# A change to a kernel

A Trainium2 kernel in raw Bass. Each change is traced through the code before it is run; then its result is given, and at the end why.

## The inputs

From the reference program:

~~~python
kernel_name = 'mk_gnn_ffn_d1_gnn_r8_1ae234'
~~~

The reference program's inputs, by name, type and shape:

~~~text
x: float32 [6250, 512]
src: int32 [100000]
dst: int32 [100000]
edge_attr_8: float32 [100000, 8]
L0_gnn_Wq: float32 [512, 512]
L0_gnn_bq: float32 [512]
L0_gnn_Wk: float32 [512, 512]
L0_gnn_bk: float32 [512]
L0_gnn_Wv: float32 [512, 512]
L0_gnn_bv: float32 [512]
L0_gnn_Wo: float32 [512, 512]
L0_gnn_bo: float32 [512]
L0_ffn_Wa: float32 [3, 160, 160]
L0_ffn_ba: float32 [3, 160]
L0_ffn_Ws: float32 [3, 160, 160]
L0_ffn_bs: float32 [3, 160]
~~~

## The kernel

This version passes the check below. Parts that the changes do not touch are left out, as marked.

~~~python
import concourse.bass as bass
from concourse import mybir
from contextlib import ExitStack
class Program:
    def __init__(self, nc, ctx):
        self.nc, self.ctx = nc, ctx
        self.queues = {e: [] for e in ("sync", "gpsimd", "scalar", "vector", "tensor")}
        self.sems, self.counts = {}, {}
    def token(self, stream, n):
        if stream not in self.sems:
            self.sems[stream] = self.ctx.enter_context(self.nc.semaphore("s_" + stream))
            self.counts[stream] = 0
        self.counts[stream] += n
        return (stream, self.counts[stream])
    def op(self, eng, stream, fn, *waits):
        tok = self.token(stream, 1)
        self.queues[eng].append((fn, waits, stream, 1))
        return tok
    def dma(self, eng, stream, fn, *waits):
        tok = self.token(stream, 16)
        self.queues[eng].append((fn, waits, stream, 16))
        return tok
    def plain(self, eng, fn, *waits):
        self.queues[eng].append((fn, waits, None, 0))
    def emit(self, name, eng):
# ... lines 26 to 32 left out
        for fn, waits, stream, n in self.queues[name]:
            need = {}
# ... lines 35 to 43 left out
            if stream is not None:
                ins.then_inc(self.sems[stream], n)
def build(nc, x, src, dst, attr, wq, bq, wk, bk, wv, bv, wo, bo, waT, ba, wsT, bs, out):
    f32, i32 = mybir.dt.float32, mybir.dt.int32
    bf16, u16 = mybir.dt.bfloat16, mybir.dt.uint16
    ALU, ACT, AX = mybir.AluOpType, mybir.ActivationFunctionType, mybir.AxisListType
    N, E, D, H = 6250, 100000, 512, 8
    W = 49
    TS = 782
    T = 832
    NB = T // 16
    REC = 10
# ... lines 56 to 59 left out
    with ctx:
        P = Program(nc, ctx)
        op, dma = P.op, P.dma
        def sb(name, shape, dt):
            return ctx.enter_context(nc.sbuf_tensor(name, shape, dt))
        def dram(name, shape, dt):
            return nc.dram_tensor(name, shape, dt, kind="Internal").ap()
# ... lines 67 to 69 left out
        recd = dram("rec_scratch", (128 * T, REC), f32)
        loTd = dram("lo_rows", (TS * 128,), bf16)
        srcTd = dram("src_rows", (TS * 128,), u16)
        loSd = dram("lo_sorted", (T * 128,), bf16)
        sfd = dram("seg_flags", (T * 128,), bf16)
        widd = dram("tile_window", (896,), i32)
        R1 = sb("R1", [128, W * YW], f32)
        R2 = sb("R2", [128, T * REC], f32)
        R3 = sb("R3", [128, TS * REC], f32)
        rowR = sb("rowR", [128, 2, 2048], bf16)
        ident = sb("ident", [128, 128], f32)
        iotaF = sb("iotaF", [128, 128], f32)
# ... lines 82 to 91 stand in the diff
        PS = ctx.enter_context(nc.psum_tensor("banks", [128, 8 * 512], f32))
        BK = [PS[:, 512 * i:512 * i + 512] for i in range(8)]
        def carve(base, start=0):
            at = [start]
            def take(n, dt=f32):
                words = n if dt in (f32, i32) else (n + 1) // 2
                v = base[:, at[0]:at[0] + words]
                at[0] += words
                assert at[0] <= base.shape[1], (base.name, at[0])
                return v if dt == f32 else v.bitcast(dt)
            return take
        a = carve(R1)
        iotaI = a(128).bitcast(i32)
        pI = a(1).bitcast(i32)
# ... lines 106 to 109 left out
        W3 = [a(2048).rearrange("p (c n) -> p c n", c=4) for _ in range(3)]
        Bs = a(1536, bf16)
        ar = carve(R2)
# ... lines 113 to 117 left out
        c_iota = op("vector", "cv", lambda e: e.tensor_copy(iotaF[:, :], iotaI), k1)
        c_pidx = op("vector", "cv", lambda e: e.tensor_copy(pidx[:, :], pI), k2)
        c_id = op("vector", "cv", lambda e: e.tensor_scalar(ident[:, :], iotaF[:, :], pidx[:, 0:1], None, ALU.is_equal), c_pidx)
        c_low = op("vector", "cv", lambda e: e.tensor_scalar(low, iotaF[:, :], pidx[:, 0:1], None, ALU.is_lt))
        c_upp = op("vector", "cv", lambda e: e.tensor_scalar(upp, iotaF[:, :], pidx[:, 0:1], None, ALU.is_gt))
        c_onesf = op("vector", "cv", lambda e: e.memset(onesf, 1.0))
        c_ones = op("vector", "cv", lambda e: e.memset(ones[:, :], 1.0))
        c_np = op("vector", "cv", lambda e: e.tensor_scalar(npidx[:, :], pidx[:, 0:1], -1.0, None, ALU.mult), c_pidx)
        c_one1 = op("vector", "cv", lambda e: e.memset(one1[:, :], 1.0))
        def split_bias(tag, parts, bf, br, bt, dst3, wait):
            n = 512 * len(parts)
            ld = [dma("sync", tag + "l", lambda e, i=i, b_=b_: e.dma_start(bf[0:1, 512 * i:512 * i + 512], b_.rearrange("(a n) -> a n", a=1)), wait)
                  for i, b_ in enumerate(parts)]
            u = op("vector", tag, lambda e: e.tensor_copy(bt[0:1, 0, 0:n], bf[0:1, 0:n]), ld)
            u = op("vector", tag, lambda e: e.tensor_tensor(br[0:1, 0:n], bf[0:1, 0:n], bt[0:1, 0, 0:n], ALU.subtract), u)
            u = op("vector", tag, lambda e: e.tensor_copy(bt[0:1, 1, 0:n], br[0:1, 0:n]), u)
# ... lines 134 to 147 stand in the diff
        def2 = R2[:, :].rearrange("p (t r) -> p t r", r=REC)
        z1 = op("vector", "v", lambda e: e.memset(srcI[:, TAIL:TS], 8191))
# ... lines 150 to 165 stand in the diff
        r4 = op("vector", "v", lambda e: e.tensor_scalar(tI, srcI, 7, None, ALU.logical_shift_right))
# ... lines 167 to 172 stand in the diff
        stu = a(7 * 128, u16).rearrange("p (c n) -> p c n", c=7)
        for c in range(7):
            n = min(128, TS - 128 * c)
            m1 = op("tensor", "tr", lambda e, c=c, n=n: e.transpose(BK[c % 2][0:n, 0:128], loF[:, 128 * c:128 * c + n], ident[:, :]), r6, c_id,
                    tr[-2] if c >= 2 else None)
            m2 = op("tensor", "tr", lambda e, c=c, n=n: e.transpose(BK[c % 2][0:n, 128:256], srcF[:, 128 * c:128 * c + n], ident[:, :]), r3)
            v1 = op("vector", "v", lambda e, c=c, n=n: e.tensor_copy(stl[0:n, c, :], BK[c % 2][0:n, 0:128]), m1, m2)
            v2 = op("vector", "v", lambda e, c=c, n=n: e.tensor_copy(stu[0:n, c, :], BK[c % 2][0:n, 128:256]), m2)
            tr.append(v2)
        t_rows = []
        for st, dd in ((stl, loTd), (stu, srcTd)):
            t_rows.append(dma("sync", "rw", lambda e, st=st, dd=dd: e.dma_start(dd[0:768 * 128].rearrange("(c p n) -> p c n", p=128, n=128), st[:, 0:6, :]), tr[-1]))
            t_rows.append(dma("sync", "rw", lambda e, st=st, dd=dd: e.dma_start(dd[768 * 128:TS * 128].rearrange("(p n) -> p n", n=128), st[0:14, 6, :]), tr[-1]))
        a2 = carve(R1, 6144 + 4 + 512 + 768 + 6 * TS + 2 * 448)
        Abf = [a2(8 * 128, bf16).rearrange("p (t n) -> p t n", n=128) for _ in range(2)]
        Bbf = [a2(8 * W, bf16).rearrange("p (t n) -> p t n", n=W) for _ in range(3)]
        AT = [a2(8 * 128).rearrange("p (t n) -> p t n", n=128) for _ in range(2)]
        Cs = [a2(W * 9).rearrange("p (n t) -> p n t", t=9) for _ in range(3)]
        keep9 = a2(W * 9).rearrange("p (n t) -> p n t", t=9)
        GB = a2(8 * W).rearrange("p (t n) -> p t n", n=W)
# ... lines 193 to 199 stand in the diff
        stg = [a2(512) for _ in range(3)]
        rowsS = [ar(1024, u16) for _ in range(3)]
        rowsL = [rowR[:, 0, 0:1024], rowR[:, 0, 1024:2048], rowR[:, 1, 0:1024]]
        NCH = (TS + 7) // 8
# ... lines 204 to 222 stand in the diff
        mv = small[:, 12:16].rearrange("p (a n) -> p a n", a=2)
        rs = small[:, 16:20].rearrange("p (a n) -> p a n", a=2)
        xl, xTt, pj, stv, lnd = {}, {}, {}, {}, {}
        stored = {}
        OUTS = (Qd, Kd, Vd)
        def load_x(w):
            n = rows_of[w]
            xl[w] = dma("sync", f"x{w % 3}", lambda e: e.dma_start(xin[w % 3][0:n, :], x[128 * w:128 * w + n, :]), xTt.get((w - 3, "T")), r1)
        def ln_stats(w, xt, n, wait, tag, slot):
            b1 = op("vector", tag, lambda e: e.bn_stats(st6[0:n, slot, :], xt), wait)
            b2 = op("vector", tag, lambda e: e.bn_aggr(mv[0:n, slot, :], st6[0:n, slot, :]), b1)
            b3 = op("vector", tag, lambda e: e.tensor_scalar(rs[0:n, slot, 0:1], mv[0:n, slot, 1:2], 1e-5, None, ALU.add), b2)
# ... lines 235 to 237 left out
        def proj_ln(w):
            n, xt = rows_of[w], xin[w % 3]
            b5 = ln_stats(w, xt[0:n, :], n, xl[w], "ln", w % 2)
            lnd[w] = op("vector", "ln", lambda e: e.tensor_scalar(xt[0:n, :], xt[0:n, :], mv[0:n, w % 2, 0:1], rs[0:n, w % 2, 0:1],
                        ALU.subtract, ALU.mult), b5)
        def proj_T(w):
            n, xt = rows_of[w], xin[w % 3]
            for c in range(4):
                last = op("tensor", "pt", lambda e, c=c: e.transpose(BK[3][:, 128 * c:128 * c + n], xt[0:n, 128 * c:128 * c + 128],
# ... lines 247 to 250 left out
        def proj_M(w, m):
            n = rows_of[w]
            i = 3 * w + m
            bank = BK[4 + i % 3]
            for c in range(4):
                op("tensor", "pj", lambda e, c=c: e.matmul(bank[0:n, :], xT[w % 2][:, c, 0:n], W3[m][:, c, :], start=(c == 0), stop=False),
                   xTt[w], wl[m], stv.get(i - 3))
            pj[(w, m)] = op("tensor", "pj", lambda e: e.matmul(bank[0:n, :], ones[0:3, 0:n], Bs[0:3, 512 * m:512 * m + 512], start=False, stop=True),
                            c_ones, c_b3)
            stv[i] = op("scalar", "ps", lambda e: e.activation(stg[i % 3][0:n, :], bank[0:n, :], ACT.Copy, scale=0.125 if m == 0 else 1.0),
                        pj[(w, m)], stored.get(i - 3))
            stored[i] = dma("sync", f"st{i % 3}", lambda e: e.dma_start(OUTS[m][128 * w:128 * w + n, :], stg[i % 3][0:n, :]), stv[i])
# ... lines 263 to 265 left out
                     lambda w=w: proj_M(w, 0), lambda w=w: proj_M(w, 1), lambda w=w: proj_M(w, 2)]
        at_unit = [0]
        def next_unit():
            if at_unit[0] < len(proj):
                proj[at_unit[0]]()
                at_unit[0] += 1
        for w in range(3):
            load_x(w)
# ... lines 274 to 280 stand in the diff
            hist.append(last)
            if c % 3 == 2:
                next_unit()
        sHt = a2(W)
        sC = a2(W)
        sTi = a2(W).bitcast(i32)
        sTf = a2(W)
        sInc = a2(W)
        z0 = a2(W)
        q1 = op("vector", "v", lambda e: e.tensor_copy(sHt, BK[0][:, 0:W]), hist[-1])
        q0 = op("vector", "v", lambda e: e.memset(z0, 0.0))
        m1 = op("tensor", "hb", lambda e: e.matmul(BK[1][:, 0:W], upp, sHt, start=True, stop=True), q1, c_upp)
        m2 = op("tensor", "hb", lambda e: e.matmul(BK[1][:, 64:64 + W], onesf, sHt, start=True, stop=True), q1, c_onesf)
        q2 = op("vector", "v", lambda e: e.tensor_scalar(sC, BK[1][:, 64:64 + W], 127.0, None, ALU.add), m2)
# ... lines 295 to 297 left out
        q6 = op("vector", "v", lambda e: e.tensor_tensor_scan(sInc, z0, sTf, 0.0, ALU.add, ALU.add), q5, q0)
        q7 = op("vector", "v", lambda e: e.tensor_tensor(sC, sInc, sTf, ALU.subtract), q6)
        t_base = op("vector", "v", lambda e: e.scalar_tensor_tensor(Cs[2][:, :, 8], sC, 128.0, BK[1][:, 0:W], ALU.mult, ALU.add), q7, m1)
        k9 = op("vector", "v", lambda e: e.memset(keep9, 1.0))
        k9 = op("vector", "v", lambda e: e.memset(keep9[:, :, 0:1], 0.0), k9)
        wI = a2(7).bitcast(i32)
# ... lines 304 to 313 left out
        rowt, gsum, rk, scat, ATt, Gt, Ht, Cst = {}, {}, {}, {}, {}, {}, {}, {}
        abt = {}
        HB = (0, 7)
# ... lines 317 to 334 left out
        def s_scan(c):
            n = chn[c]
            bank = BK[HB[c % 2]][:, 0:W * 9]
# ... lines 338 to 341 left out
            Cst[c] = op("vector", "cs", lambda e: e.tensor_tensor_scan(Cs[c % 3].rearrange("p n t -> p (n t)"), keep9.rearrange("p n t -> p (n t)"), bank, 0.0,
                        ALU.mult, ALU.add), v, k9, Gt.get(c - 3))
        def s_g(c):
            for j in range(chn[c]):
                Gt[c] = op("tensor", "sg", lambda e, j=j: e.matmul(BK[1 + c % 2][:, j * W:(j + 1) * W], AT[c % 2][:, j, :], Cs[c % 3][:, :, j], start=True, stop=True),
                           ATt[c], Cst[c], gsum.get(c - 2), q11)
        scr_free = [None, None]
        def s_rank(c, j):
            t = 8 * c + j
            rk[c] = scr_free[j % 2] = op("vector", "rk", lambda e: e.scalar_tensor_tensor(scr[j % 2], rowsS[c % 3][:, 128 * j:128 * j + 128], srcF[:, t:t + 1], low,
                       ALU.is_equal, ALU.mult, accum_out=rank[:, c % 2, j:j + 1]), rowt[c][1], c_low, gsum.get((c - 2, "u")), scr_free[j % 2])
        def s_place(c):
            n, k = chn[c], c % 2
            pf, pi, af, bf_, av = sm[0][:, 0:n], sm[1].bitcast(i32)[:, 0:n], sm[2][:, 0:n], sm[3][:, 0:n], sm[4][:, 0:n]
            last = lambda: gsum[(c, "z")]
            def step(fn, *w):
                def f():
                    gsum[(c, "z")] = op("vector", "sv", fn, gsum.get((c, "z")), *w)
                return f
            def gb():
                gsum[(c, "z")] = op("vector", "sv", lambda e: e.tensor_tensor(GB[:, 0:n, :], BK[1 + k][:, 0:n * W].rearrange("p (t n) -> p t n", n=W),
                                    Bbf[c % 3][:, 0:n, :], ALU.mult), Gt[c], gsum.get(c - 1))
            def red():
                gsum[c] = gsum[(c, "z")] = op("vector", "sv", lambda e: e.tensor_reduce(psel[:, k, 0:n], GB[:, 0:n, :], AX.X, ALU.add), gsum[(c, "z")])
# ... lines 366 to 372 stand in the diff
                        recd, bass.IndirectOffsetOnAxis(ap=ridx[:, c % 4, j:j + 1], axis=0), rec[:, t, :], None,
                        bounds_check=128 * T - 1, oob_is_err=False), u7, r1, r2, r6, t_def)
            return [gb, red, u1, step(lambda e: e.tensor_copy(pi, pf)),
                    step(lambda e: e.tensor_scalar(pi, pi, 7, None, ALU.logical_shift_right)),
                    step(lambda e: e.tensor_copy(af, pi)),
                    step(lambda e: e.scalar_tensor_tensor(bf_, af, -128.0, pf, ALU.mult, ALU.add)),
                    step(lambda e: e.tensor_tensor(av, af, inv[:, 8 * c:8 * c + n], ALU.add), r7), fin]
        s_rows(0)
# ... lines 381 to 388 left out
        for c in range(NCH):
            if c + 2 < NCH:
                s_rows(c + 2)
                s_ab(c + 2)
            if c + 1 < NCH:
# ... lines 394 to 396 left out
            if c + 1 < NCH:
                s_g(c + 1)
            steps = s_place(c)
            for j in range(max(len(steps), 8)):
                if j < len(steps):
                    steps[j]()
                if c + 1 < NCH and j < chn[c + 1]:
                    s_rank(c + 1, j)
            if c % 4 < 3:
                next_unit()
        while at_unit[0] < len(proj):
# ... lines 408 to 418 stand in the diff
        recS = R2[:, :].rearrange("p (b t r) -> p b t r", t=16, r=REC)
        s1 = op("vector", "v", lambda e: e.tensor_copy(loS[:, :], R2[:, :].rearrange("p (t r) -> p t r", r=REC)[:, :, 8]), t_rec)
        s2 = op("vector", "v", lambda e: e.tensor_copy(dstS[:, :], R2[:, :].rearrange("p (t r) -> p t r", r=REC)[:, :, 9].bitcast(i32)))
        s3 = op("scalar", "a", lambda e: e.copy(L.rearrange("p b h t -> p b t h"), recS[:, :, :, 0:8]), t_rec, scat_all)
        s4 = op("vector", "v", lambda e: e.memset(Mall[:, :, :], -BIG))
        loT = R3[:, T * 8:T * 8 + 896].rearrange("p (c n) -> p c n", n=128)
        loTb = small[:, 0:448].bitcast(bf16).rearrange("p (c n) -> p c n", n=128)
        sfb = small[:, 448:896].bitcast(bf16).rearrange("p (c n) -> p c n", n=128)
        en = small[:, 896:1024]
        te = []
        for c in range(7):
            n = min(128, T - 128 * c)
            m1 = op("tensor", "u", lambda e, c=c, n=n: e.transpose(BK[c % 2][0:n, 0:128], loS[:, 128 * c:128 * c + n], ident[:, :]), s1, te[c - 2] if c >= 2 else None,
                    phaseA)
            v1 = op("vector", "u2", lambda e, c=c, n=n: e.tensor_copy(loT[0:n, c, :], BK[c % 2][0:n, 0:128]), m1, s3)
            v2 = op("vector", "u2", lambda e, c=c, n=n: e.tensor_copy(loTb[0:n, c, :], loT[0:n, c, :]), v1)
            v3 = op("vector", "u2", lambda e, c=c, n=n: e.tensor_tensor(sfb[0:n, c, 1:128], loT[0:n, c, 1:128], loT[0:n, c, 0:127], ALU.is_equal), v1)
# ... lines 436 to 467 stand in the diff
            def f(e):
                if st["r"] is None:
                    st["r"] = [e.alloc_register(f"{st['tag']}{j}") for j in range(16)]
                return e.reg_load(st["r"], widr[0:1, 16 * b_:16 * b_ + 16])
            P.plain(st["eng"], f, t_wid)
        def win(e, st, t):
            return e.snap(st["r"][t % 16], min_val=0, max_val=W - 1)
        def in_slots(jobs):
            for _, _, f in sorted(((s_, n_, f) for n_, (s_, f) in enumerate(jobs)), key=lambda z: z[:2]):
                f()
        def rows2(b_, store, tag, wait):
            store[b_] = dma("sync", f"{tag}{b_ % 2}", lambda e: e.dma_start(rowR[:, b_ % 2, :], loSd[2048 * b_:2048 * b_ + 2048]
                            .rearrange("(a n) -> a n", a=1).broadcast_to([128, 2048])), wait)
        def one_hot_T(h_, rtok, store, free):
            b_ = h_ // 2
            o = ohT[h_ % 2]
# ... lines 484 to 495 stand in the diff
        pe1 = regs("tensor", "pw")
        dv1 = regs("vector", "dw")
# ... lines 498 to 511 stand in the diff
        def p1_sf(b_):
            sft[b_] = dma("sync", f"sf{b_ % 2}", lambda e: e.dma_start(sfr[b_ % 2], sfd[2048 * b_:2048 * b_ + 2048].rearrange("(a t n) -> a t n", a=1, n=128)
                          .broadcast_to([8, 16, 128])), t_ss, fet.get((b_ - 2, "s")))
        def p1_t1(b_):
            fet[(b_, "t")] = op("tensor", "lt", lambda e: e.transpose(BK[3][:, 0:128], L[:, b_, :, :].rearrange("p h t -> p (h t)"), ident[:, :]), lb[b_],
                                fet.get(b_ - 1))
        def p1_scan(b_):
            fet[(b_, "s")] = op("vector", "sc", lambda e: e.tensor_tensor_scan(Fs[b_ % 2], sfr[b_ % 2], BK[3][:, 0:128], -BIG, ALU.add, ALU.max),
                                fet[(b_, "t")], sft[b_], fet.get((b_ - 2, "p")))
# ... lines 521 to 531 stand in the diff
            pent[b_] = op("vector", "mu", lambda e: e.tensor_scalar(pen[k], BK[4 + k][:, 0:256].rearrange("p (t n) -> p t n", n=16)[:, :, 8], -1.0, BIG,
                          ALU.add, ALU.mult), mt[16 * b_ + 15], mu.get(16 * b_ - 17))
        def p1_mu(t):
            b_, k, j = t // 16, t // 16 % 2, t % 16
            def f(e):
                mw = Mall[:, bass.ds(win(e, dv1, t), 1), :].rearrange("p a n -> p (a n)")
                return e.scalar_tensor_tensor(mw, BK[4 + k][:, 16 * j:16 * j + 8], pen[k][:, j:j + 1], mw, ALU.add, ALU.max)
            mu[t] = op("vector", "mu", f, pent[b_], mu.get(t - 1), s4)
        rows2(0, rt, "r", [t_ss, ATt[NCH - 1]])
        rows2(1, rt, "r", [t_ss, ATt[NCH - 1]])
        one_hot_T(0, rt, oht, [clr, c_np])
        one_hot_T(1, rt, oht, [clr, c_np])
        for t in range(KR):
            gather_k(t)
        jobs = []
        job = lambda s_, f: jobs.append((s_, f))
        for b_ in range(NB):
            s_ = 16 * b_
            if b_ >= 2:
                job(s_ - 16 - 6.5, lambda b_=b_: rows2(b_, rt, "r", [t_ss, oht[2 * b_ - 3]]))
            job(s_ + 2, lambda b_=b_: p1_sf(b_))
            job(s_ + 18.6, lambda b_=b_: p1_lb(b_))
# ... lines 554 to 569 stand in the diff
            job(t + 2.5, lambda t=t: p1_rd(t))
            if t + KR < T:
                job(t + 1.35, lambda t=t: gather_k(t + KR))
        in_slots(jobs)
        mx_all = mu[T - 1]
# ... lines 575 to 639 stand in the diff
        xr = [d(512) for _ in range(4)]
        yn = [d(512) for _ in range(2)]
        yT = [d(512).rearrange("p (c n) -> p c n", c=4) for _ in range(2)]
        xn = [d(512) for _ in range(4)]
        h1 = [e_(512) for _ in range(3)]
        h2 = [e_(512) for _ in range(3)]
        FT = e_(512)
        W0 = e_(320)
# ... lines 648 to 657 left out
        sc = [e_(160) for _ in range(4)]
        ini = [op("vector", "w", lambda e, t_=t_: e.memset(t_, 0.0), pass2) for t_ in (W1a, W1s, W1b, W2t, b01, b2r)]
        ft0 = op("vector", "w", lambda e: e.memset(FT, 0.0))
        wt = []
        def wload(dst_, src_):
# ... lines 663 to 705 left out
        def f_ln(w):
# ... lines 707 to 720 left out
            v5 = op("vector", "fl", lambda e: e.tensor_copy(fv[:, :, 2:4], xo[0:n, 105:107].rearrange("p (a f) -> p a f", a=1).broadcast_to([n, 2, 2])), v)
            v6 = op("vector", "fl", lambda e: e.tensor_scalar(s[0:n, 112:115], xo[0:n, 0:3], 0.5, None, ALU.is_gt), v)
            xnt[w] = [v4, v5, v6]
        def f_masks(w):
            n, s = rows_of[w], sc[w % 4]
            mk, ad, su = s[0:n, 112:113], s[0:n, 113:114], s[0:n, 114:115]
            u1 = op("vector", "fm", lambda e: e.tensor_tensor(s[0:n, 115:116], mk, ad, ALU.mult), xnt[w])
            u2 = op("vector", "fm", lambda e: e.tensor_tensor(s[0:n, 116:117], mk, su, ALU.mult), u1)
# ... lines 729 to 764 left out
        def f_h2(g):
# ... lines 766 to 768 left out
            m2 = []
# ... lines 770 to 835 left out
        def _(e):
            P.emit("sync", e)
        @block.gpsimd
        def _(e):
            P.emit("gpsimd", e)
        @block.scalar
        def _(e):
            P.emit("scalar", e)
        @block.vector
        def _(e):
            P.emit("vector", e)
        @block.tensor
        def _(e):
# ... lines 849 to 852 left out
def kernel(**inputs):
# ... lines 854 to 859 left out
    for name in _INS:
# ... lines 861 to 865 left out
        args.append(nc.dram_tensor(f"in_{name}_dram", a.shape, _mybir.dt.from_np(a.dtype), kind="ExternalInput").ap())
    for i, (shape, dtype) in enumerate(_OUTS):
        args.append(nc.dram_tensor(f"out_{i}_dram", shape, _mybir.dt.from_np(_np.dtype(dtype)), kind="ExternalOutput").ap())
# ... lines 869 to 871 left out
~~~

## The check

Each version is built for the chip and then run in the instruction-level simulator with its race detector on. The run must end, and the outputs must be finite and agree with the reference within bounds. A version can fail by a data race, a semaphore race, a deadlock, NaN or inf, wrong values, a read of memory that it has not written, or a refusal by the build. The simulator fills memory that was never written with NaN and refuses most reads of bytes that still belong to an earlier tile.

## Change 1, to the kernel above

~~~diff
--- before.py
+++ after.py
@@ -82,10 +82,10 @@
         pidx = sb("pidx", [128, 1], f32)
         loS = sb("loS", [128, T], f32)
         dstS = sb("dstS", [128, T], i32)
-        loEnd = sb("loEnd", [128, T], f32)
+        endP = sb("endP", [128, T], f32)
         widr = sb("widr", [1, T], i32)
         Mall = sb("Mall", [128, W, 8], f32)
-        small = sb("small", [128, 3100], f32)
+        small = sb("small", [128, 3200], f32)
         ones = sb("ones", [3, 128], bf16)
         npidx = sb("npidx", [128, 1], f32)
         one1 = sb("one1", [128, 1], f32)
@@ -134,14 +134,13 @@
             u = op("vector", tag, lambda e: e.tensor_tensor(bf[0:1, 0:n], br[0:1, 0:n], bt[0:1, 1, 0:n], ALU.subtract), u)
             u = op("vector", tag, lambda e: e.tensor_copy(bt[0:1, 2, 0:n], bf[0:1, 0:n]), u)
             return [dma("sync", tag + "s", lambda e, i=i: e.dma_start(dst3[i:i + 1, 0:n], bt[0:1, i, 0:n]), u) for i in range(3)]
-        wl = [dma("sync", f"w{n}", lambda e, n=n, w_=w_: e.dma_start(W3[n], w_.rearrange("(c p) n -> p c n", p=128)))
-              for n, w_ in enumerate((wq, wk, wv))]
         srcI = a(TS).bitcast(i32)
         dstI = a(TS).bitcast(i32)
         tI = a(TS).bitcast(i32)
         srcF = a(TS)
         hiF = a(TS)
         inv = a(TS)
+        nlo0 = loS[:, 0:TS]
         rec = R3[:, :].rearrange("p (t r) -> p t r", r=REC)
         FULL = 127 * TS
         TAIL = E - FULL
@@ -150,16 +149,18 @@
         z2 = op("vector", "v", lambda e: e.memset(dstI[:, TAIL:TS], 0))
         d1 = op("gpsimd", "g", lambda e: e.memset(R2[:, :], 0.0))
         d2 = op("gpsimd", "g", lambda e: e.memset(def2[:, :, 8:9], -1.0), d1)
-        t_def = dma("sync", "def", lambda e: e.dma_start(recd.rearrange("(p t) r -> p (t r)", p=128), R2[:, :]), d2)
         ls = []
         for name, t_, v_ in (("ls", srcI, src), ("ld", dstI, dst)):
             zt = z1 if name == "ls" else z2
             ls.append([dma("sync", name, lambda e, t_=t_, v_=v_: e.dma_start(t_[0:127, :], v_[0:FULL].rearrange("(p t) -> p t", t=TS)), zt),
                        dma("sync", name, lambda e, t_=t_, v_=v_: e.dma_start(t_[127:128, 0:TAIL], v_[FULL:E].rearrange("(p t) -> p t", p=1)), zt)])
+        t_def = dma("sync", "def", lambda e: e.dma_start(recd.rearrange("(p t) r -> p (t r)", p=128), R2[:, :]), d2)
         at8 = R2[:, 0:TS * 8]
         d3 = op("gpsimd", "g", lambda e: e.memset(R2[:, TAIL * 8:TS * 8], 0.0), t_def)
         la = [dma("sync", "la", lambda e: e.dma_start(at8[0:127, :], attr[0:FULL, :].rearrange("(p t) h -> p (t h)", t=TS)), d3, t_def),
               dma("sync", "la", lambda e: e.dma_start(at8[127:128, 0:TAIL * 8], attr[FULL:E, :].rearrange("(p t) h -> p (t h)", p=1)), d3, t_def)]
+        wl = [dma("sync", f"w{n}", lambda e, n=n, w_=w_: e.dma_start(W3[n], w_.rearrange("(c p) n -> p c n", p=128)))
+              for n, w_ in enumerate((wq, wk, wv))]
         r1 = op("scalar", "a", lambda e: e.copy(rec[:, :, 0:8], at8.rearrange("p (t h) -> p t h", h=8)), la)
         r2 = op("vector", "v", lambda e: e.tensor_copy(rec[:, :, 9:10].bitcast(i32), dstI.rearrange("p (t a) -> p t a", a=1)), ls[1])
         r3 = op("vector", "v", lambda e: e.tensor_copy(srcF, srcI), ls[0])
@@ -167,6 +168,7 @@
         r5 = op("vector", "v", lambda e: e.tensor_copy(hiF, tI), r4)
         r6 = op("vector", "v", lambda e: e.scalar_tensor_tensor(rec[:, :, 8:9].rearrange("p t a -> p (t a)"), hiF, -128.0, srcF, ALU.mult, ALU.add), r5)
         r7 = op("vector", "v", lambda e: e.tensor_scalar(inv, hiF, 48.5, 1048576.0, ALU.is_gt, ALU.mult), r5)
+        r8 = op("vector", "v", lambda e: e.tensor_scalar(nlo0, rec[:, :, 8:9].rearrange("p t a -> p (t a)"), -1.0, None, ALU.mult), r6)
         loF = rec[:, :, 8]
         tr = []
         stl = a(7 * 128, bf16).rearrange("p (c n) -> p c n", c=7)
@@ -193,7 +195,7 @@
         rank = a2(2 * 8).rearrange("p (a t) -> p a t", a=2)
         psel = a2(2 * 8).rearrange("p (a t) -> p a t", a=2)
         sm = [a2(8) for _ in range(6)]
-        ridx = a2(4 * 8).bitcast(i32).rearrange("p (a t) -> p a t", a=4)
+        ridx = small[:, 64:96].bitcast(i32).rearrange("p (a t) -> p a t", a=4)
         scr = [a2(128) for _ in range(2)]
         xin = [ar(512) for _ in range(3)]
         xT = [a2(512).rearrange("p (c n) -> p c n", c=4) for _ in range(2)]
@@ -204,19 +206,26 @@
         chn = [min(8, TS - 8 * c) for c in range(NCH)]
         def bcast_last(ap, n, m):
             return ap.rearrange("p (t a) -> p t a", a=1).broadcast_to([128, n, m])
-        def build_AB(c, slot_wait, b_on_pool=False):
+        def build_AB(c, slot_wait, b_on_pool=False, a_on_act=False):
             n = chn[c]
+            if a_on_act:
+                for j in range(n):
+                    ta = op("scalar", "aa", lambda e, j=j: e.activation(Abf[c % 2][:, j, :], iotaF[:, :], ACT.Abs, bias=nlo0[:, 8 * c + j:8 * c + j + 1]),
+                            r8, c_iota, slot_wait)
+                ta = op("scalar", "aa", lambda e: e.activation(Abf[c % 2][:, 0:n, :], Abf[c % 2][:, 0:n, :], ACT.Relu, bias=one1[:, 0:1], scale=-1.0), ta, c_one1)
             lo_c = rec[:, 8 * c:8 * c + n, 8:9].broadcast_to([128, n, 128])
             io = iotaF[:, :].rearrange("p (a n) -> p a n", a=1).broadcast_to([128, n, 128])
-            ta = op("vector", "ab", lambda e: e.tensor_tensor(Abf[c % 2][:, 0:n, :], lo_c, io, ALU.is_equal), r6, c_iota, slot_wait)
+            if not a_on_act:
+                ta = op("vector", "ab", lambda e: e.tensor_tensor(Abf[c % 2][:, 0:n, :], lo_c, io, ALU.is_equal), r6, c_iota, slot_wait)
             if b_on_pool:
+                tb = None
                 for j in range(n):
                     tb = op("gpsimd", "bp", lambda e, j=j: e.tensor_scalar(Bbf[c % 3][:, j, :], iotaF[:, 0:W], hiF[:, 8 * c + j:8 * c + j + 1], None, ALU.is_equal),
                             r5, c_iota, slot_wait)
                 return [ta, tb]
             hi_c = bcast_last(hiF[:, 8 * c:8 * c + n], n, W)
             io2 = iotaF[:, 0:W].rearrange("p (a n) -> p a n", a=1).broadcast_to([128, n, W])
-            tb = op("vector", "ab", lambda e: e.tensor_tensor(Bbf[c % 3][:, 0:n, :], hi_c, io2, ALU.is_equal), r5)
+            tb = op("vector", "ab", lambda e: e.tensor_tensor(Bbf[c % 3][:, 0:n, :], hi_c, io2, ALU.is_equal), r5, slot_wait)
             return [ta, tb]
         c_b3 = split_bias("b3", (bq, bk, bv), Bf, Br, Bt, Bs, r1)
         st6 = small[:, 0:12].rearrange("p (a n) -> p a n", a=2)
@@ -274,7 +283,7 @@
         proj_ln(0)
         hist = []
         for c in range(NCH):
-            t_ab = build_AB(c, hist[c - 2] if c >= 2 else None, True)
+            t_ab = build_AB(c, hist[c - 2] if c >= 2 else None, c % 3 == 1, c % 3 == 2)
             for j in range(chn[c]):
                 last = op("tensor", "hi", lambda e, c=c, j=j: e.matmul(BK[0][:, 0:W], Abf[c % 2][:, j, :], Bbf[c % 3][:, j, :],
                           start=(c == 0 and j == 0), stop=(c == NCH - 1 and j == chn[c] - 1)), t_ab, tr[-1])
@@ -366,7 +375,7 @@
             def u1():
                 gsum[(c, "u")] = gsum[(c, "z")] = op("vector", "sv", lambda e: e.tensor_tensor(pf, psel[:, k, 0:n], rank[:, k, 0:n], ALU.add), gsum[c], rk[c])
             def fin():
-                u7 = op("vector", "sv", lambda e: e.scalar_tensor_tensor(ridx[:, c % 4, 0:n], bf_, float(T), av, ALU.mult, ALU.add), gsum[(c, "z")], scat.get(c - 4))
+                u7 = gsum["fin"] = op("vector", "sv", lambda e: e.scalar_tensor_tensor(ridx[:, c % 4, 0:n], bf_, float(T), av, ALU.mult, ALU.add), gsum[(c, "z")], scat.get(c - 4))
                 for j in range(n):
                     t = 8 * c + j
                     scat[c] = dma("gpsimd", f"sc{c % 4}", lambda e, t=t, j=j: e.indirect_dma_start(
@@ -408,11 +417,11 @@
             next_unit()
         scat_all = [scat[c] for c in range(NCH - 4, NCH)]
         proj_all = [stored[i] for i in range(3 * W - 3, 3 * W)]
-        phaseA = [pj[(W - 1, 2)], stv[3 * W - 1], gsum[NCH - 1], rk[NCH - 1]]
+        phaseA = [pj[(W - 1, 2)], stv[3 * W - 1], gsum[NCH - 1], rk[NCH - 1], gsum["fin"]]
         Qall = R1[:, 0:W * 512].rearrange("p (w n) -> p w n", n=512)
         t_q = dma("sync", "q", lambda e: e.dma_start(Qall[:, 0:W - 1, :], Qd[0:(W - 1) * 128, :].rearrange("(w p) n -> p w n", p=128)),
-                  phaseA, proj_all, scat_all)
-        z3 = op("vector", "v", lambda e: e.memset(Qall[:, W - 1, :], 0.0), phaseA, proj_all, scat_all)
+                  phaseA, proj_all)
+        z3 = op("vector", "v", lambda e: e.memset(Qall[:, W - 1, :], 0.0), phaseA, proj_all)
         t_q2 = dma("sync", "q", lambda e: e.dma_start(Qall[0:106, W - 1, :], Qd[(W - 1) * 128:N, :]), z3, phaseA, proj_all)
         t_rec = dma("sync", "rec", lambda e: e.dma_start(R2[:, :], recd.rearrange("(p t) r -> p (t r)", p=128)), scat_all, phaseA)
         L = R3[:, 0:T * 8].rearrange("p (b h t) -> p b h t", h=8, t=16)
@@ -436,32 +445,33 @@
             v4 = op("vector", "u2", lambda e, c=c, n=n: e.memset(sfb[0:n, c, 0:1], 0.0))
             v5 = op("vector", "u2", lambda e, c=c, n=n: e.tensor_scalar(en[0:n, 0:127], sfb[0:n, c, 1:128], -1.0, 1.0, ALU.mult, ALU.add), v3, te[-1] if te else None)
             v6 = op("vector", "u2", lambda e, c=c, n=n: e.memset(en[0:n, 127:128], 1.0))
-            v7 = op("vector", "u2", lambda e, c=c, n=n: e.scalar_tensor_tensor(en[0:n, :], loT[0:n, c, :], 1.0, en[0:n, :], ALU.add, ALU.mult), v5, v6)
-            v8 = op("vector", "u2", lambda e, c=c, n=n: e.tensor_scalar(en[0:n, :], en[0:n, :], -1.0, None, ALU.add), v7)
             v9 = op("vector", "u2", lambda e, c=c, n=n: e.tensor_scalar(sfb[0:n, c, :], sfb[0:n, c, :], -1.0, BIG, ALU.add, ALU.mult), v5, v4)
-            m2 = op("tensor", "u", lambda e, c=c, n=n: e.transpose(BK[c % 2][:, 128:128 + n], en[0:n, :], ident[0:n, 0:n]), v8)
-            te.append(op("vector", "u2", lambda e, c=c, n=n: e.tensor_scalar(loEnd[:, 128 * c:128 * c + n], BK[c % 2][:, 128:128 + n], -1.0, None, ALU.mult), m2))
-        nlo = op("vector", "u2", lambda e: e.tensor_scalar(loS[:, :], loS[:, :], -1.0, None, ALU.mult), te[-1])
+            m2 = op("tensor", "u", lambda e, c=c, n=n: e.transpose(BK[c % 2][:, 128:128 + n], en[0:n, :], ident[0:n, 0:n]), v5, v6)
+            te.append(op("vector", "u2", lambda e, c=c, n=n: e.tensor_copy(endP[:, 128 * c:128 * c + n], BK[c % 2][:, 128:128 + n]), m2))
         t_ss = []
         for st, dd in ((loTb, loSd), (sfb, sfd)):
             t_ss.append(dma("sync", "rx", lambda e, st=st, dd=dd: e.dma_start(dd[0:768 * 128].rearrange("(c p n) -> p c n", p=128, n=128), st[:, 0:6, :]), te[-1]))
             t_ss.append(dma("sync", "rx", lambda e, st=st, dd=dd: e.dma_start(dd[768 * 128:T * 128].rearrange("(p n) -> p n", n=128), st[0:64, 6, :]), te[-1]))
         b = carve(R2)
         KR = 8
+        PR = 4
+        HA = 5
         Kr = [b(512) for _ in range(KR)]
-        prod = [b(512) for _ in range(3)]
+        prod = [b(512) for _ in range(PR)]
         ohT = [b(8 * 128).rearrange("p (t n) -> p t n", n=128) for _ in range(2)]
         c3 = carve(small)
-        oh = [c3(8 * 128).rearrange("p (t n) -> p t n", n=128) for _ in range(2)]
+        ohb = [c3(8 * 128, bf16).rearrange("p (t n) -> p t n", n=128) for _ in range(5)]
         sfr = [c3(128, bf16) for _ in range(2)]
-        Lr = [c3(128).rearrange("p (h t) -> p h t", h=8) for _ in range(2)]
-        Fs = [c3(128) for _ in range(2)]
-        Fe = [c3(9 * 16).rearrange("p (h t) -> p h t", h=9) for _ in range(2)]
+        FeP = [[c3(9 * 16, bf16).rearrange("p (h t) -> p h t", h=9) for _ in range(3)] for _ in range(2)]
         pen = [c3(16) for _ in range(2)]
-        fe2 = [op("vector", "v", lambda e, k=k: e.memset(Fe[k][:, 8, :], 1.0), t_ss) for k in range(2)]
+        c5 = carve(R3, T * 8)
+        Lr = [c5(128).rearrange("p (h t) -> p h t", h=8) for _ in range(2)]
+        Fs = [c5(128) for _ in range(2)]
+        Fm = [c5(9 * 16).rearrange("p (h t) -> p h t", h=9) for _ in range(2)]
         rt, oht, kt, qt, prt, redt, sft, lb = {}, {}, {}, {}, {}, {}, {}, {}
         clr = [s1, s2, s3]
-        QB = (0, 1, 2, 6, 7)
+        QB = (0, 1, 2)
+        TB = (6, 7)
         def regs(eng_name, tag):
             return {"r": None, "tag": tag, "eng": eng_name}
         def load_regs(st, b_):
@@ -484,12 +494,14 @@
             v = op("scalar", "oh", lambda e: e.activation(o, rowR[:, b_ % 2, 1024 * (h_ % 2):1024 * (h_ % 2) + 1024].rearrange("p (t n) -> p t n", n=128),
                    ACT.Abs, bias=npidx[:, 0:1]), rtok[b_], free)
             store[h_] = op("scalar", "oh", lambda e: e.activation(o, o, ACT.Relu, bias=one1[:, 0:1], scale=-1.0), v)
-        def one_hot(h_, j, neg, store, free):
-            t = 8 * h_ + j
-            o = oh[h_ % 2]
-            store[(h_, "a")] = op("scalar", "eo", lambda e: e.activation(o[:, j, :], iotaF[:, :], ACT.Abs, bias=neg[:, t:t + 1]), free)
-            if j == 7:
-                store[h_] = op("scalar", "eo", lambda e: e.activation(o, o, ACT.Relu, bias=one1[:, 0:1], scale=-1.0), store[(h_, "a")])
+        def turn(h_, q, stream, dst_, need, store, free):
+            bank = BK[TB[(2 * h_ + q) % 2]]
+            for j in range(4):
+                m = op("tensor", stream, lambda e, j=j: e.transpose(bank[:, 128 * j:128 * j + 128], ohT[h_ % 2][:, 4 * q + j, :], ident[:, :]),
+                       need[h_], tfree[(2 * h_ + q) % 2])
+            store[(h_, "m")] = m
+            store[h_] = tfree[(2 * h_ + q) % 2] = op("scalar", stream + "e", lambda e: e.copy(dst_[:, 4 * q:4 * q + 4, :], bank.rearrange("p (t n) -> p t n", n=128)), m, free)
+        tfree = [None, None]
         def gather_k(t):
             kt[t] = dma("gpsimd", f"k{t % KR}", lambda e: e.indirect_dma_start(Kr[t % KR], None, Kd, bass.IndirectOffsetOnAxis(ap=dstS[:, t:t + 1], axis=0),
                         bounds_check=N - 1, oob_is_err=False), prt.get(t - KR), clr, proj_all, phaseA)
@@ -498,14 +510,18 @@
         def p1_q(t):
             if t % 16 == 0:
                 load_regs(pe1, t // 16)
-            qt[t] = op("tensor", "q1", lambda e: e.matmul(BK[QB[t % 5]], ohT[(t // 8) % 2][:, t % 8, :], Qall[:, bass.ds(win(e, pe1, t), 1), :],
-                       start=True, stop=True), oht[t // 8], prt.get(t - 5), t_q, t_q2, te[-1])
+            qt[t] = op("tensor", "q1", lambda e: e.matmul(BK[QB[t % 3]], ohT[(t // 8) % 2][:, t % 8, :], Qall[:, bass.ds(win(e, pe1, t), 1), :],
+                       start=True, stop=True), oht[t // 8], prt.get(t - 3), t_q, t_q2, te[-1])
         def p1_pr(t):
-            prt[t] = op("vector", "pr", lambda e: e.tensor_tensor(prod[t % 3], BK[QB[t % 5]], Kr[t % KR], ALU.mult), qt[t], kt[t], redt.get(t - 3))
+            prt[t] = op("vector", "pr", lambda e: e.tensor_tensor(prod[t % PR], BK[QB[t % 3]], Kr[t % KR], ALU.mult), qt[t], kt[t], redt.get(t - PR))
         def p1_rd(t):
             b_, k = t // 16, t // 16 % 2
-            redt[t] = op("vector", "rd", lambda e: e.tensor_reduce(Lr[k][:, :, t % 16], prod[t % 3].rearrange("p (h d) -> p h d", h=8), AX.X, ALU.add),
-                         prt[t], lb.get(b_ - 2), t_ss)
+            r = [op("vector", "rd", lambda e: e.tensor_reduce(Lr[k][:, 0:HA, t % 16], prod[t % PR][:, 0:64 * HA].rearrange("p (h d) -> p h d", d=64), AX.X, ALU.add),
+                    prt[t], lb.get(b_ - 2), t_ss)]
+            for h in range(HA, 8):
+                r.append(op("scalar", "ra", lambda e, h=h: e.activation(prod[t % PR][:, 64 * h:64 * h + 64], prod[t % PR][:, 64 * h:64 * h + 64], ACT.Copy,
+                            accum_out=Lr[k][:, h, t % 16:t % 16 + 1]), prt[t], lb.get(b_ - 2), t_ss))
+            redt[t] = [r[0], r[-1]]
         fet, eot, mt, mu, pent = {}, {}, {}, {}, {}
         def p1_lb(b_):
             lb[b_] = op("vector", "lb", lambda e: e.tensor_tensor(L[:, b_, :, :], L[:, b_, :, :], Lr[b_ % 2], ALU.add), redt[16 * b_ + 15], s3)
@@ -521,11 +537,26 @@
         def p1_t2(b_):
             k = b_ % 2
             m2 = fet[(b_, "p")] = op("tensor", "lt", lambda e: e.transpose(BK[3][:, 128:256], Fs[k], ident[:, :]), fet[(b_, "s")])
-            fet[b_] = op("scalar", "fe", lambda e: e.copy(Fe[k][:, 0:8, :], BK[3][:, 128:256].rearrange("p (h t) -> p h t", h=8)), m2, mt.get(16 * (b_ - 2) + 15), fe2)
+        def p1_fm(b_):
+            k = b_ % 2
+            ev = endP[:, 16 * b_:16 * b_ + 16].rearrange("p (a t) -> p a t", a=1)
+            fr = fet.get((b_ - 2, "lo"))
+            fet[(b_, "m8")] = op("vector", "fm1", lambda e: e.tensor_copy(Fm[k][:, 8:9, :], ev), fr, te[-1], t_ss)
+            fet[b_] = fet[(b_, "m")] = op("vector", "fm1", lambda e: e.tensor_tensor(Fm[k][:, 0:8, :], BK[3][:, 128:256].rearrange("p (h t) -> p h t", h=8),
+                                          ev.broadcast_to([128, 8, 16]), ALU.mult), fet[(b_, "p")])
+            fet[(b_, "hi")] = op("scalar", "fe", lambda e: e.copy(FeP[k][0], Fm[k]), fet[b_], mt.get(16 * (b_ - 2) + 15), t_ss)
+        def p1_f2(b_):
+            k = b_ % 2
+            fet[(b_, "r")] = op("vector", "fm1", lambda e: e.tensor_tensor(Fm[k], Fm[k], FeP[k][0], ALU.subtract), fet[(b_, "hi")])
+            fet[(b_, "mid")] = op("scalar", "fe", lambda e: e.copy(FeP[k][1], Fm[k]), fet[(b_, "r")])
+        def p1_f3(b_):
+            k = b_ % 2
+            fet[(b_, "lo")] = op("vector", "fm1", lambda e: e.tensor_tensor(FeP[k][2], Fm[k], FeP[k][1], ALU.subtract), fet[(b_, "mid")])
         def p1_mt(t):
             b_, k, j = t // 16, t // 16 % 2, t % 16
-            mt[t] = op("tensor", "mt", lambda e: e.matmul(BK[4 + k][:, 16 * j:16 * j + 9], oh[(t // 8) % 2][:, t % 8, :], Fe[k][:, :, j], start=True, stop=True),
-                       eot[t // 8], fet[b_], mu.get(16 * (b_ - 2) + 15), te[-1])
+            for i in range(3):
+                mt[t] = op("tensor", "mt", lambda e, i=i: e.matmul(BK[4 + k][:, 16 * j:16 * j + 9], ohb[(t // 8) % 5][:, t % 8, :], FeP[k][i][:, :, j],
+                           start=(i == 0), stop=(i == 2)), eot[t // 8], fet[(b_, "lo")], fet[(b_, "mid")], mu.get(16 * (b_ - 2) + 15))
         def p1_pen(b_):
             k = b_ % 2
             load_regs(dv1, b_)
@@ -554,16 +585,19 @@
             job(s_ + 20.6, lambda b_=b_: p1_t1(b_))
             job(s_ + 22.6, lambda b_=b_: p1_scan(b_))
             job(s_ + 24.6, lambda b_=b_: p1_t2(b_))
-            for i in range(2):
-                for j in range(8):
-                    job(s_ + 18.7 + 8 * i + j, lambda b_=b_, i=i, j=j: one_hot(2 * b_ + i, j, loEnd, eot, [mt.get(8 * (2 * b_ + i) - 9), te[-1], t_ss]))
+            job(s_ + 26.6, lambda b_=b_: p1_fm(b_))
+            job(s_ + 27.6, lambda b_=b_: p1_f2(b_))
+            job(s_ + 28.6, lambda b_=b_: p1_f3(b_))
             for j in range(16):
-                job(s_ + 27.2 + j, lambda t=16 * b_ + j: p1_mt(t))
+                job(s_ + 29.7 + j * 0.9, lambda t=16 * b_ + j: p1_mt(t))
             job(s_ + 45.2, lambda b_=b_: p1_pen(b_))
             for j in range(16):
                 job(s_ + 46.4 + 0.5 * j - (0.2 if j % 2 else 0), lambda t=16 * b_ + j: p1_mu(t))
         for h_ in range(2, 2 * NB):
-            job(8 * h_ - 6.4, lambda h_=h_: one_hot_T(h_, rt, oht, [qt[8 * h_ - 9]]))
+            job(8 * h_ - 4.4, lambda h_=h_: one_hot_T(h_, rt, oht, [qt[8 * h_ - 9], eot[(h_ - 2, "m")]]))
+        for h_ in range(2 * NB):
+            for q in range(2):
+                job(8 * h_ + 0.3 + 2 * q, lambda h_=h_, q=q: turn(h_, q, "tu", ohb[h_ % 5], oht, eot, [mt.get(8 * (h_ - 5) + 7), t_ss]))
         for t in range(T):
             job(t, lambda t=t: p1_q(t))
             job(t + 1.3, lambda t=t: p1_pr(t))
@@ -575,65 +609,68 @@
         pass1 = [mu[T - 1], qt[T - 1], redt[T - 1], lb[NB - 1], mt[T - 1]]
         Yall = R1[:, :].rearrange("p (w n) -> p w n", n=YW)
         Vr, pv = Kr, prod
-        YB = [PS[:, 0:1024], PS[:, 1024:2048], PS[:, 3072:4096]]
+        YB = [PS[:, 0:1024], PS[:, 1024:2048]]
+        c6 = carve(small)
+        oh = [c6(8 * 128).rearrange("p (t n) -> p t n", n=128) for _ in range(2)]
         rt2, oht2, vt, mgt, pt, pvt, yt, ya, oh2, lst = {}, {}, {}, {}, {}, {}, {}, {}, {}, {}
         def gather_v(t):
             vt[t] = dma("gpsimd", f"k{t % KR}", lambda e: e.indirect_dma_start(Vr[t % KR], None, Vd, bass.IndirectOffsetOnAxis(ap=dstS[:, t:t + 1], axis=0),
                         bounds_check=N - 1, oob_is_err=False), prt[T - KR + t % KR] if t < KR else pvt[t - KR])
         def p2_mg(t):
-            b_, k, j = t // 16, t // 16 % 2, t % 16
-            if j == 0:
-                load_regs(pe1, b_)
-            mgt[t] = op("tensor", "mg", lambda e: e.matmul(BK[4 + k][:, 8 * j:8 * j + 8], ohT[(t // 8) % 2][:, t % 8, :],
-                        Mall[:, bass.ds(win(e, pe1, t), 1), :], start=True, stop=True), oht2[t // 8], lst.get(b_ - 2), mx_all)
-        def p2_p(b_):
-            k = b_ % 2
-            lst[b_] = op("vector", "lp", lambda e: e.tensor_tensor(L[:, b_, :, :], L[:, b_, :, :], BK[4 + k][:, 0:128].rearrange("p (t h) -> p h t", h=8), ALU.subtract),
-                         mgt[16 * b_ + 15], mx_all)
-            pt[b_] = op("scalar", "ex", lambda e: e.activation(L[:, b_, :, :], L[:, b_, :, :], ACT.Exp), lst[b_])
+            h_, j = t // 8, t % 8
+            if t % 16 == 0:
+                load_regs(pe1, t // 16)
+            mgt[t] = op("tensor", "mg", lambda e: e.matmul(BK[4 + h_ % 2][:, 8 * j:8 * j + 8], ohT[h_ % 2][:, j, :],
+                        Mall[:, bass.ds(win(e, pe1, t), 1), :], start=True, stop=True), oht2[h_], lst.get(h_ - 2), mx_all)
+        def p2_p(h_):
+            lh = L[:, h_ // 2, :, 8 * (h_ % 2):8 * (h_ % 2) + 8]
+            lst[h_] = op("vector", "lp", lambda e: e.tensor_tensor(lh, lh, BK[4 + h_ % 2][:, 0:64].rearrange("p (t h) -> p h t", h=8), ALU.subtract),
+                         mgt[8 * h_ + 7], mx_all)
+            pt[h_] = op("scalar", "ex", lambda e: e.activation(lh, lh, ACT.Exp), lst[h_])
         def p2_pv(t):
             ph = L[:, t // 16, :, t % 16]
-            pvt[t] = op("vector", "pv", lambda e: e.tensor_tensor(pv[t % 3].rearrange("p (h d) -> p h d", h=8), Vr[t % KR].rearrange("p (h d) -> p h d", h=8),
-                        ph.rearrange("p (h a) -> p h a", a=1).broadcast_to([128, 8, 64]), ALU.mult), vt[t], pt[t // 16], yt.get(t - 3), pass1)
+            w_ = [vt[t], pt[t // 8], yt.get(t - PR), pass1]
+            pvt[t] = [op("vector", "pv", lambda e: e.tensor_tensor(pv[t % PR][:, 0:64 * HA].rearrange("p (h d) -> p h d", d=64),
+                         Vr[t % KR][:, 0:64 * HA].rearrange("p (h d) -> p h d", d=64),
+                         ph[:, 0:HA].rearrange("p (h a) -> p h a", a=1).broadcast_to([128, HA, 64]), ALU.mult), w_)]
+            for h in range(HA, 8):
+                m = op("scalar", "pa", lambda e, h=h: e.activation(pv[t % PR][:, 64 * h:64 * h + 64], Vr[t % KR][:, 64 * h:64 * h + 64], ACT.Copy,
+                       scale=ph[:, h:h + 1]), w_)
+            pvt[t].append(m)
             o = oh[(t // 8) % 2][:, t % 8, :]
-            op("tensor", "yt", lambda e: e.matmul(YB[t % 3][:, 512:520], o, ph, start=True, stop=True), pt[t // 16], oh2[t // 8], ya.get(t - 3), pass1)
-            yt[t] = op("tensor", "yt", lambda e: e.matmul(YB[t % 3][:, 0:512], o, pv[t % 3], start=True, stop=True), pvt[t])
+            op("tensor", "yt", lambda e: e.matmul(YB[t % 2][:, 512:520], o, ph, start=True, stop=True), pt[t // 8], oh2[t // 8], ya.get(t - 2), pass1)
+            yt[t] = op("tensor", "yt", lambda e: e.matmul(YB[t % 2][:, 0:512], o, pv[t % PR], start=True, stop=True), pvt[t])
         def p2_ya(t):
             if t % 16 == 0:
                 load_regs(dv1, t // 16)
             def f(e):
                 yw = Yall[:, bass.ds(win(e, dv1, t), 1), :].rearrange("p a n -> p (a n)")
-                return e.tensor_tensor(yw, yw, YB[t % 3][:, 0:520], ALU.add)
+                return e.tensor_tensor(yw, yw, YB[t % 2][:, 0:520], ALU.add)
             ya[t] = op("vector", "ya", f, yt[t], ya.get(t - 1), y0, y1)
-        rows2(0, rt2, "r", [oht[2 * NB - 1]])
-        rows2(1, rt2, "r", [oht[2 * NB - 1]])
-        one_hot_T(0, rt2, oht2, qt[T - 1])
-        one_hot_T(1, rt2, oht2, qt[T - 1])
+        for b_ in range(2):
+            rows2(b_, rt2, "r", [oht[2 * NB - 1]])
         for t in range(KR):
             gather_v(t)
         HW_ = (W * YW) // 2
         y0 = op("vector", "v", lambda e: e.memset(R1[:, 0:HW_], 0.0), pass1)
         y1 = op("gpsimd", "g", lambda e: e.memset(R1[:, HW_:W * YW], 0.0), pass1)
         jobs.clear()
-        for b_ in range(NB):
-            s_ = 16 * b_
-            if b_ >= 2:
-                job(s_ - 28, lambda b_=b_: rows2(b_, rt2, "r", [oht2[2 * b_ - 3]]))
-            for j in range(16):
-                job(s_ - 14.9 + 0.5 * j, lambda t=16 * b_ + j: p2_mg(t))
-            job(s_ - 4.6, lambda b_=b_: p2_p(b_))
-            for i in range(2):
-                for j in range(8):
-                    job(s_ + 8 * i + j - 8.7, lambda b_=b_, i=i, j=j: one_hot(2 * b_ + i, j, loS, oh2, [yt.get(8 * (2 * b_ + i) - 9), nlo, pass1]))
-        for h_ in range(2, 2 * NB):
-            job(8 * h_ - 20 if h_ % 2 == 0 else 8 * h_ - 25, lambda h_=h_: one_hot_T(h_, rt2, oht2, [mgt[8 * h_ - 9]]))
+        for b_ in range(2, NB):
+            job(16 * b_ - 22, lambda b_=b_: rows2(b_, rt2, "r", [oht2[2 * b_ - 3]]))
+        for h_ in range(2 * NB):
+            job(8 * h_ - 16.4, lambda h_=h_: one_hot_T(h_, rt2, oht2, [qt[T - 1], mt[T - 1], eot[(2 * NB - 1, "m")], mgt.get(8 * h_ - 9), oh2.get((h_ - 2, "m"))]))
+            for j in range(8):
+                job(8 * h_ - 14.2 + 0.5 * j, lambda t=8 * h_ + j: p2_mg(t))
+            job(8 * h_ - 8.1, lambda h_=h_: p2_p(h_))
+            for q in range(2):
+                job(8 * h_ - (7.3 if q == 0 else 4.3), lambda h_=h_, q=q: turn(h_, q, "tv", oh[h_ % 2], oht2, oh2, [yt.get(8 * h_ - 13 + 4 * q), pass1]))
         for t in range(T):
             job(t, lambda t=t: p2_pv(t))
-            job(t + 2.3, lambda t=t: p2_ya(t))
+            job(t + 1.9, lambda t=t: p2_ya(t))
             if t + KR < T:
                 job(t + 0.1, lambda t=t: gather_v(t + KR))
         in_slots(jobs)
-        pass2 = [ya[T - 1], yt[T - 1], pvt[T - 1]]
+        pass2 = [ya[T - 1], yt[T - 1], pvt[T - 1], pt[2 * NB - 1], oh2[2 * NB - 1]]
         d = carve(R2)
         e_ = carve(R3)
         WoS = d(2048).rearrange("p (c n) -> p c n", c=4)
~~~

### Trace

1. Hunks in order.
   - `loEnd` becomes `endP`; `small` grows to 3200 words.
   - The `wl` and `t_def` DMAs move later on sync. `nlo0` is a view of `loS`, filled by `r8`.
   - `ridx` moves from R1 to `small[:, 64:96]`.
   - `build_AB` gains an ACT path, and `tb` on vector now waits `slot_wait`. The histogram rotates engines by `c % 3`.
   - `gsum["fin"]` joins `phaseA`; `t_q` and `z3` drop `scat_all`.
   - The tile-end pass stores a flag; `nlo` is gone.
   - R2, `small` and the R3 tail are recarved. QB=(0,1,2), TB=(6,7). `turn` replaces `one_hot`.
   - Reductions split between vector and ACT. F is split into three bf16 parts, three matmuls per `p1_mt`.
   - Pass 2 works by half blocks; YB has two slots; `pass2` grows.

2. Space.
   - `small`: ohb 5·512=2560, sfr 128 → 2688, FeP 6·72=432 → 3120, pen 32 → 3152 ≤ 3200.
   - R2: 4096+2048+2048=8192 ≤ 8320.
   - R3: 6656+256+256+288=7456 ≤ 7820.
   - The whole SBUF grows by only 400 bytes per partition.

3. Moved DMAs. `la` waits `d3`, which waits `t_def`; `t_def` waits `d2` on gpsimd. Each token is created before its waiter. Every later wait also names an earlier token, so no cycle can form. The danger is instead a `.get` that returns None because its job comes later.

4. `nlo0` in `loS`. `r8` waits `r6`, and the ACT Abs ops wait `r8`. Could `s1` overwrite `loS` early? `s1` waits `t_rec`, which waits `phaseA`; the ACT ops feed `hist`, read before `q1`. Closed. Values: |n−lo| ≤ 127 is exact in bf16, and Relu(1−x) gives the one-hot. The Relu waits the last Abs.

5. Slots in the histogram. Abf[c%2] at c=2 (ACT) follows c=0 (vector); the wait is `hist[0]`, whose matmuls waited c=0's writers. Bbf[c%3] at c=3 waits `hist[1]`, and PE order puts `hist[0]` before it. The last chunk, c=97, has n=6 and 97%3=1, so B is on pool and A on vector.

6. `t_q` without `scat_all`. The scatters read `rec` (R3) and `ridx`, now in `small`, so R1 is no longer theirs. `u7` reads `sm` and `av` in R1; `gsum["fin"]` holds the last `u7`. Does loTb (`small` 0:448) hit live `ridx`? `v1` waits `s3`, and `s3` waits `scat_all`. Whether another view uses words 64:96 while `ridx` is live lies in left-out lines; the printed ones of the projection phase end at 20.

7. End flags. `v5` writes 1−equal into `en[0:127]` and `v6` writes column 127; `m2` waits both. The next `v5` waits `te[-1]`, which protects `en`. `v9` rewrites sfb after `v5`. `t_ss` waits the last `te`, later on vector than each `v9`.

8. Recarved regions. ohb overlaps loTb, sfb and en; the `turn` copy waits `t_ss`. Lr, Fs and Fm overlap loT: both reductions wait `t_ss`, the scan waits `sft`, whose DMA waits `t_ss`, and `m8` names it. FeP's first write waits `t_ss`.

9. `turn` in pass 1. The bank is 6+q, since (2h+q)%2=q. Transposes wait `oht[h]` and the last copy from that bank.
   - First trip: `tfree` is None, but `oht` waits `clr`, behind `t_rec` and `phaseA`, covering bank 6's projection and bank 7's scan.
   - ohb[h%5] is reused after `mt[8(h-5)+7]`. For h=5 that is mt[7], job 36.0, against turn at 40.3. For h=6, mt[15] is at 43.2 against 48.3. Both exist.
   - `one_hot_T(h)` at 8h−4.4 waits `qt[8h-9]` (slot 8h−9) and `(h-2,"m")` (slot 8h−13.7, the q=1 value).
   - `rows2(b)` at 16b−22.5 indexes `oht[2b-3]`, made at 16b−28.4. Present.

10. Q and reductions. `p1_q(t)` waits `prt[t-3]`, slot t−1.7. `p1_pr(t)` waits `redt[t-4]`, slot t−1.5, a list of both engines' ends. The in-place ACT writes cover columns 320:512, while vector reads 0:320. `lb` waits both ends of tile 16b+15, and engine order covers the other fifteen. Accumulated outputs go to one column per head; the Trainium skill's ScalarE pages describe the accumulator output as a sum along the free dimension.

11. F chain. m8, m (vector) → hi (ACT) → r (vector, in place) → mid (ACT) → lo (vector), each naming its predecessor. hi waits mt of block b−2, slot 16b+11.2 against 16b+26.6; mid and lo inherit it. Fm is reused after `(b-2,"lo")`, slot 16b−3.4. Bank 3: `t1(b+1)` waits `fet[b]`, now the vector read of columns 128:256.

12. `p1_mt` issues start, middle, stop back to back on one column range. The Trainium skill's PSUM page says a second open group's first matmul would clear the first one's bits; here each group closes before the next starts in that bank. Three bf16 parts carry about 24 bits, so the maximum survives. Column 8 is 1+0+0. Padding slots have lo=−1, and their one-hot is zero. Bank 4+k is free after `mu[16(b-2)+15]`, slot 16b+21.7 against 16b+29.7.

13. Pass 2 order. For half h: one_hot_T −16.4, mg −14.2 to −10.7, p −8.1, turns −7.3 and −4.3, first use 0 (all plus 8h).
    - `mgt[8h-9]` is made at 8h−26.7 and `(h-2,"m")` at 8h−20.3, both before one_hot_T. `lst[h-2]` at 8h−24.1 precedes mg.
    - `rows2(b)` at 16b−22 needs `oht2[2b-3]` at 16b−40.4. Present.
    - Registers: `load_regs(pe1, b)` at 16b−14.2 serves both halves; the next load is at 16b+1.8, after the last use at 16b−2.7.

14. `oh` in pass 2 overlaps ohb. Its copy waits `pass1`, which holds `mt[T-1]`. The reuse wait is `yt[8h-13+4q]`: for h=2, q=0 that is yt[3], the last reader of columns 0..3; q=1 gives yt[7].

15. YB has two slots: banks 0,1 and 2,3. `yt(t)` waits `ya[t-2]`, slot t−0.1, made before t. Banks 4,5 hold mg and 6,7 the turns, all disjoint. prod slots wait `yt[t-4]`. Kr slots wait the two-engine `pvt[t-8]`. The last gather, t=831, waits pvt[823].

16. Operands. ACT Copy with a [128,1] fp32 scale is an ordinary pointer operand. `tensor_tensor` in the F chain takes at most one PSUM input. Nested lists of waits go one level deeper (`w_` → `pass1` → `redt`); the flattening is in left-out lines of `emit`, and the printed code already passes lists inside lists.

17. No fault emerges. The riskiest new accesses are the ohb writes over the transposed rows and the five-slot reuse, closed by `[mt.get(8 * (h_ - 5) + 7), t_ss]`. Residual doubt rests on unseen views of `small` and the accumulator form. The forecast is that the version passes.

Verdict before the run: it passes the check (chance of passing: 80 in 100).

### Result

The version passed the check.

## Why change 1 passed

A near version failed with a data race:

~~~text
PsumBankConflict: PSUM bank conflict (core 0): PE WRITE(banks) and the earlier DVE READ(banks) both use PSUM bank 1, partitions 0-31, and nothing orders them: the earlier instruction is DVE instruction #5412 and engine PE is only synchronized with DVE instructions through #5410.
Prior Instruction I-43879 : DVE TensorTensor out=[dt.float32@R1_set:R[DVE_tmp_43884][[25480, 128], [1, 520]]] in=[dt.float32@R1_set:R[DVE_tmp_43884][[25480, 128], [1, 520]], dt.float32@banks_set:[[4096, 128], [1, 520]]] op=AluOpType.add  update:S[s_ya]++1
[cut]
~~~

From that version to this one:

~~~diff
--- before.py
+++ after.py
@@ -667,5 +667,5 @@
         for t in range(T):
             job(t, lambda t=t: p2_pv(t))
-            job(t + 2.3, lambda t=t: p2_ya(t))
+            job(t + 1.9, lambda t=t: p2_ya(t))
             if t + KR < T:
                 job(t + 0.1, lambda t=t: gather_v(t + KR))
~~~

The place that decides is the move from three Y slots to two: `YB = [PS[:, 0:1024], PS[:, 1024:2048]]`. `p2_pv(t)` now guards its bank with `ya.get(t - 2)`. That is a Python lookup, so the wait exists only if `p2_ya(t - 2)` was traced earlier. With `job(t + 1.9, lambda t=t: p2_ya(t))` that job sits at slot t − 0.1, before `p2_pv(t)` at t, for every t ≥ 2.

The near version has `t + 2.3`. There `p2_ya(t - 2)` lands at t + 0.3, the lookup returns None, and the matmul carries no wait for the add that still reads its bank. The message shows this: the prior instruction is the DVE add over 520 columns of `banks` from offset 0, so slot 0, banks 0 and 1. The PE write to bank 1 is likely `YB[t % 2][:, 512:520]`. PE was synchronized with DVE through #5410 only, while the add is #5412.

With three slots, 2.3 was sound: `ya.get(t - 3)` was traced at t − 0.7. The deciding rule comes from the code (`.get` on a dict filled in slot order). The message reports the missing order, and the PSUM page says such an overlap raises `PSUM_COLLISION` on the chip; not run there.

The trace in hindsight. The forecast was right. Step 15 decided it: `yt(t)` waits `ya[t-2]`, "slot t−0.1, made before t", recounted as t − 2 + 1.9. Step 17 ranked the `ohb` writes as riskiest, but their nearest lookup has 4.3 slots to spare (36.0 against 40.3), while the Y slot has 0.1, and that is the one the near version broke. Step 3 had named the danger in general: a `.get` that returns None because its job comes later. Step 16 on nested wait lists and step 6 on other views of `small` rested on left-out lines. The pass settles both for the checker, and with them the accumulator form on ACT; it settles nothing about the chip.

To carry over. When a change cuts the number of rotating PSUM slots and waits are looked up with `.get` in a dict filled by slot-sorted jobs, compute the slot of the job that makes each token: it must be below the slot of the job that looks it up.
